# A change to a kernel

A Trainium2 kernel in Tile. Each change is traced through the code before it is run; then its result is given, and at the end why.

## The inputs

From the reference program:

~~~python
kernel_name = 'mk_adj_resnorm_d1_adj_256_054488'
def setup_inputs(seed: int = 0):
    np.random.seed(seed)
    _w = jnp.asarray
    def _rec_inputs():
        import jax
        import jax.numpy as jnp
        _gk = jax.random.key(seed)
        x = -7.109e-05 + 0.9999 * jax.random.normal(jax.random.fold_in(_gk, 1), (8, 2048, 256), jnp.float32)
        _a = jax.random.bernoulli(jax.random.fold_in(_gk, 2), 0.00390625, (2048, 2048))
        _a = jnp.logical_or(_a, jnp.swapaxes(_a, -1, -2))
        _a = jnp.logical_or(_a, jnp.eye(2048, dtype=bool))
        adj = _a.astype(jnp.int32)
        return x, adj
    x, adj = _rec_inputs()
    def _L0_gnn_setup():
        import jax, jax.numpy as jnp
        import numpy as np
        EPS = 1e-05
        def _layernorm(x, g, b):
            mu = jnp.mean(x, axis=-1, keepdims=True)
            var = jnp.mean(jnp.square(x - mu), axis=-1, keepdims=True)
            return (x - mu) * jax.lax.rsqrt(var + EPS) * g + b
        key = jax.random.key(seed)
        ks = jax.random.split(key, 8)
        F, N, C, H = (4096, 64, 256, 8)
        x = jax.random.normal(ks[0], (F, N, C), dtype=jnp.float32)
        adj = jax.random.randint(ks[1], (N, N), 0, 2, dtype=jnp.int32)
        adj = jnp.maximum(adj, jnp.eye(N, dtype=jnp.int32))
        s = 1.0 / np.sqrt(C)
        w_qkv = jax.random.normal(ks[2], (C, 3 * C), dtype=jnp.float32) * s
        w1 = jax.random.normal(ks[3], (C, C), dtype=jnp.float32) * s
        b1 = jnp.zeros((C,), dtype=jnp.float32)
        w2 = jax.random.normal(ks[4], (C, C), dtype=jnp.float32) * s
        b2 = jnp.zeros((C,), dtype=jnp.float32)
        ln1_g = jnp.ones((C,), jnp.float32)
        ln1_b = jnp.zeros((C,), jnp.float32)
        ln2_g = jnp.ones((C,), jnp.float32)
        ln2_b = jnp.zeros((C,), jnp.float32)
        return {'x': x, 'adj': adj, 'w_qkv': w_qkv, 'ln1_g': ln1_g, 'ln1_b': ln1_b, 'ln2_g': ln2_g, 'ln2_b': ln2_b, 'w1': w1, 'b1': b1, 'w2': w2, 'b2': b2}
    _L0_gnn_all = _L0_gnn_setup()
    _L0_gnn_in = {k: v for k, v in _L0_gnn_all.items() if k in ('w_qkv', 'ln1_g', 'ln1_b', 'ln2_g', 'ln2_b', 'w1', 'b1', 'w2', 'b2', )}
    del _L0_gnn_all
    return {
        "x": x,
        "adj": adj,
        "L0_gnn_w_qkv": _L0_gnn_in["w_qkv"],
        "L0_gnn_ln1_g": _L0_gnn_in["ln1_g"],
        "L0_gnn_ln1_b": _L0_gnn_in["ln1_b"],
        "L0_gnn_ln2_g": _L0_gnn_in["ln2_g"],
        "L0_gnn_ln2_b": _L0_gnn_in["ln2_b"],
        "L0_gnn_w1": _L0_gnn_in["w1"],
        "L0_gnn_b1": _L0_gnn_in["b1"],
        "L0_gnn_w2": _L0_gnn_in["w2"],
        "L0_gnn_b2": _L0_gnn_in["b2"],
    }
~~~

## The kernel

This version passes the check below.

~~~python
import math
from collections import deque
from contextlib import ExitStack
import concourse.bass as bass
import concourse.tile as tile
from concourse import mybir
from concourse._compat import with_exitstack
from concourse.masks import make_identity
F32 = mybir.dt.float32
BF16 = mybir.dt.bfloat16
I32 = mybir.dt.int32
F8 = mybir.dt.float8e5
AF = mybir.ActivationFunctionType
ALU = mybir.AluOpType
AX = mybir.AxisListType
P = 128
H = 8
D = 32
CH = 512
EPS = 1e-5
RS_MIN = 1e-19
RS_MAX = 1e25
MASKED = -57344.0
BIG = 2.0 ** 64
LOWEST = -3.0e38
def stats(nc, small, t, mhalf):
    st = small.tile([P, nc.vector.BN_STATS_DIM], F32, name="st")
    nc.vector.bn_stats(st, t)
    mv = small.tile([P, nc.vector.BN_AGGR_DIM], F32, name="mv")
    nc.vector.bn_aggr(mv, st)
    rs = small.tile([P, 1], F32, name="rs")
    nc.gpsimd.tensor_scalar(rs, mv[:, 1:2], EPS, 1.0, op0=ALU.add, op1=ALU.mult)
    nc.gpsimd.tensor_tensor(rs, rs, mhalf, ALU.pow)
    return mv, rs
def normalize(nc, dst, t, mv, rs):
    nc.vector.tensor_scalar(dst, t, mv[:, 0:1], rs, op0=ALU.subtract, op1=ALU.mult)
@with_exitstack
def fast_path(ctx, tc, cst, x, adj, out, RS):
    nc = tc.nc
    F, N, C = x.shape
    NT, NCK, TPC, MB = N // P, N // CH, CH // P, N // P
    mkp = ctx.enter_context(tc.tile_pool(name="mkp", bufs=1))
    ld = ctx.enter_context(tc.tile_pool(name="ld", bufs=5))
    kp = ctx.enter_context(tc.tile_pool(name="kp", bufs=NCK + 1))
    qp = ctx.enter_context(tc.tile_pool(name="qp", bufs=NCK + 1))
    vp = ctx.enter_context(tc.tile_pool(name="vp", bufs=NCK + 1))
    pp = ctx.enter_context(tc.tile_pool(name="pp", bufs=6))
    ap = ctx.enter_context(tc.tile_pool(name="ap", bufs=1))
    work = ctx.enter_context(tc.tile_pool(name="work", bufs=1))
    op = ctx.enter_context(tc.tile_pool(name="op", bufs=1))
    small = ctx.enter_context(tc.tile_pool(name="small", bufs=6))
    ps_s = ctx.enter_context(tc.tile_pool(name="ps_s", bufs=3, space=bass.MemoryType.PSUM))
    ps_o = ctx.enter_context(tc.tile_pool(name="ps_o", bufs=1, space=bass.MemoryType.PSUM))
    ps_d = ctx.enter_context(tc.tile_pool(name="ps_d", bufs=1, space=bass.MemoryType.PSUM))
    ctx.enter_context(tc.manual_schedule())
    ident, identb, wqkv, w1s, w2s = cst["ident"], cst["identb"], cst["wqkv"], cst["w1s"], cst["w2s"]
    def load_x(f, c):
        t = ld.tile([P, TPC, C], F32, name="in")
        nc.sync.dma_start(t, x[f, c * CH:(c + 1) * CH, :].rearrange("(j p) c -> p j c", p=P))
        return t
    mask = mkp.tile([P, MB, N], F8, name="mask")
    def turn_mask(qc, mc):
        cv = ld.tile([P, TPC, CH], BF16, name="in")
        for half in range(2):
            t = ld.tile([P, 2, CH], I32, name="in")
            q0 = qc * CH + half * 2 * P
            nc.sync.dma_start(t, adj[q0:q0 + 2 * P, mc * CH:(mc + 1) * CH].rearrange("(j p) m -> p j m", p=P))
            nc.vector.tensor_scalar(cv[:, 2 * half:2 * half + 2, :], t, 0.0, MASKED, op0=ALU.is_le, op1=ALU.mult)
        yield
        yield
        ps = ps_s.tile([P, TPC, CH], BF16, name="s")
        for r in range(TPC):
            for j in range(TPC):
                nc.tensor.transpose(ps[:, r, j * P:(j + 1) * P], cv[:, j, r * P:(r + 1) * P], identb)
        nc.scalar.copy(mask[:, mc * TPC:(mc + 1) * TPC, qc * CH:(qc + 1) * CH], ps, saturate=False)
        yield
    QT, KT, V = {}, {}, {}
    def project(f, c):
        xc = load_x(f, c)
        yield
        xT = work.tile([P, 2, CH], F32, name="turned")
        ps = ps_s.tile([P, 2, CH], F32, name="s")
        for a in range(2):
            for j in range(TPC):
                nc.tensor.transpose(ps[:, a, j * P:(j + 1) * P], xc[:, j, a * P:(a + 1) * P], ident)
        nc.scalar.copy(xT, ps)
        yield
        for store, pool, name, k0 in ((KT, kp, "kT", C), (QT, qp, "qT", 0)):
            ps = ps_s.tile([P, 2, CH], F32, name="s")
            for g in range(2):
                for a in range(2):
                    nc.tensor.matmul(ps[:, g, :], wqkv[:, a, k0 + g * P:k0 + (g + 1) * P], xT[:, a, :],
                                     start=(a == 0), stop=(a == 1))
            store[f, c] = pool.tile([P, 2, CH], F32, name=name)
            nc.scalar.copy(store[f, c], ps)
            yield
        ps = ps_s.tile([P, 2, CH], F32, name="s")
        psv = ps.rearrange("p a (b c) -> p (a b) c", c=C)
        for j in range(TPC):
            for a in range(2):
                nc.tensor.matmul(psv[:, j, :], xT[:, a, j * P:(j + 1) * P], wqkv[:, a, 2 * C:],
                                 start=(a == 0), stop=(a == 1))
        V[f, c] = vp.tile([P, TPC, C], F32, name="v")
        nc.scalar.copy(V[f, c], psv)
        yield
    PT, O, DEN, OT, DT, ACC = {}, {}, {}, {}, {}, {}
    def scores(item):
        f, qc, g, mb = item
        pt = PT[item] = pp.tile([P, 4, CH], F32, name="p")
        ps2 = [ps_s.tile([P, 2, CH], F32, name="s") for _ in range(2)]
        for half in (1, 0):
            for j in range(2):
                r = D * (2 * half + j)
                nc.tensor.matmul(ps2[half][:, j, :], KT[f, mb // TPC][r:r + D, g, (mb % TPC) * P:(mb % TPC + 1) * P],
                                 QT[f, qc][r:r + D, g, :], start=True, stop=True)
        for half, ps in enumerate(ps2):
            nc.vector.tensor_tensor(pt[:, 2 * half:2 * half + 2, :], ps,
                                    mask[:, mb, qc * CH:(qc + 1) * CH][:, None, :].to_broadcast([P, 2, CH]), ALU.add)
        nc.scalar.activation(pt, pt, AF.Exp, scale=1.0 / math.sqrt(D))
    POOLED = (0, 1, 4, 7, 10)
    MOVED = (2, 5, 8, 11)
    ALONE = [m for m in range(MB) if m not in POOLED + MOVED]
    LAST = MB - 1
    def values(item):
        f, qc, g, mb = item
        grp = (f, qc, g)
        if mb == 0:
            O[grp] = ps_o.tile([P, CH], F32, name="o")
            DEN[grp] = ps_d.tile([P, CH], F32, name="den")
        pt = PT[item]
        for h in range(4):
            r = D * h
            nc.tensor.matmul(O[grp][r:r + D, :], V[f, mb // TPC][:, mb % TPC, g * P + r:g * P + r + D], pt[:, h, :],
                             start=(mb == 0), stop=(mb == LAST))
        if mb == POOLED[1]:
            ACC[grp] = ap.tile([P, 4, CH], F32, name="acc")
            nc.gpsimd.tensor_tensor(ACC[grp], PT.pop((f, qc, g, POOLED[0])), PT.pop(item), ALU.add)
        elif mb in POOLED[2:]:
            nc.gpsimd.tensor_tensor(ACC[grp], ACC[grp], PT.pop(item), ALU.add)
        elif mb in MOVED[1:]:
            nc.gpsimd.dma_start(PT[f, qc, g, MOVED[0]], PT.pop(item), accum_op=ALU.add)
        terms = [PT.pop(item)] if mb in ALONE else []
        if mb == LAST:
            terms += [ACC.pop(grp), PT.pop((f, qc, g, MOVED[0]))]
        for n, term in enumerate(terms):
            for h in range(4):
                r = D * h
                nc.tensor.matmul(DEN[grp][r:r + D, :], cst["ones"], term[:, h, :],
                                 start=(mb == ALONE[0]), stop=(n == 2))
        if mb == LAST:
            OT[grp] = op.tile([P, CH], F32, name=f"oT{g}")
            nc.scalar.copy(OT[grp], O.pop(grp))
            DT[grp] = op.tile([P, CH], F32, name=f"dT{g}")
            nc.scalar.copy(DT[grp], DEN.pop(grp))
    def norm_stats(t):
        mv = small.tile([P, TPC, nc.vector.BN_AGGR_DIM], F32, name="mv")
        for j in range(TPC):
            st = small.tile([P, nc.vector.BN_STATS_DIM], F32, name="st")
            nc.vector.bn_stats(st, t[:, j, :])
            nc.vector.bn_aggr(mv[:, j, :], st)
        rs = small.tile([P, TPC], F32, name="rs")
        nc.gpsimd.tensor_scalar(rs, mv[:, :, 1], EPS, 1.0, op0=ALU.add, op1=ALU.mult)
        nc.gpsimd.tensor_tensor(rs, rs, cst["mhalf"], ALU.pow)
        return mv, rs
    def norm(t, mv, rs):
        nb = small.tile([P, TPC], F32, name="nb")
        nc.vector.scalar_tensor_tensor(nb, mv[:, :, 0], -1.0, rs, op0=ALU.mult, op1=ALU.mult)
        for j in range(TPC):
            nc.scalar.activation(t[:, j, :], t[:, j, :], AF.Identity, bias=nb[:, j:j + 1], scale=rs[:, j:j + 1])
    def rows(v):
        return v[:, None, :].to_broadcast([P, TPC, C])
    def tail(f, qc):
        xs = load_x(f, qc)
        rs_c = RS[:, f * NCK + qc, :].rearrange("p (j h) -> p j h", h=H)
        pd = ps_s.tile([P, 2, CH], F32, name="s")
        for g in range(2):
            dT = DT.pop((f, qc, g))
            for j in range(TPC):
                nc.tensor.transpose(pd[:, g, j * P:(j + 1) * P], dT[:, j * P:(j + 1) * P], ident)
        for g in range(2):
            nc.vector.reciprocal(rs_c[:, :, 4 * g:4 * g + 4], pd[:, g, :].rearrange("p (j c) -> p j c", c=P)[:, :, ::D])
        yield
        po = ps_s.tile([P, 2, CH], F32, name="s")
        pov = po.rearrange("p a (b c) -> p (a b) c", c=C)
        for g in range(2):
            oT = OT.pop((f, qc, g))
            for j in range(TPC):
                nc.tensor.transpose(pov[:, j, g * P:(g + 1) * P], oT[:, j * P:(j + 1) * P], ident)
        y = work.tile([P, TPC, C], F32, name="y")
        for j in range(TPC):
            nc.vector.tensor_tensor(y[:, j, :].rearrange("p (h d) -> p h d", d=D),
                                    pov[:, j, :].rearrange("p (h d) -> p h d", d=D),
                                    rs_c[:, j, :, None].to_broadcast([P, H, D]), ALU.mult)
        nc.gpsimd.tensor_tensor(y, y, xs, ALU.add)
        yield
        yield
        mv, rs = norm_stats(y)
        yield
        yield
        norm(y, mv, rs)
        yield
        py = ps_s.tile([P, 2, CH], F32, name="s")
        for a in range(2):
            for j in range(TPC):
                nc.tensor.transpose(py[:, a, j * P:(j + 1) * P], y[:, j, a * P:(a + 1) * P], ident)
        yT = work.tile([P, 2, CH], F32, name="turned")
        for a in range(2):
            nc.scalar.activation(yT[:, a, :], py[:, a, :], AF.Identity, bias=cst["be1c"][:, a:a + 1],
                                 scale=cst["g1c"][:, a:a + 1])
        nc.gpsimd.tensor_tensor(y, y, rows(cst["g1r"]), ALU.mult)
        nc.gpsimd.tensor_tensor(y, y, rows(cst["be1b2r"]), ALU.add)
        yield
        ph = ps_s.tile([P, 2, CH], F32, name="s")
        for d in range(2):
            for a in range(2):
                nc.tensor.matmul(ph[:, d, :], w1s[:, a, d * P:(d + 1) * P], yT[:, a, :], start=(a == 0), stop=(a == 1))
        hT = work.tile([P, 2, CH], F32, name="hT")
        for d in range(2):
            nc.scalar.activation(hT[:, d, :], ph[:, d, :], AF.Relu, bias=cst["b1s"][:, d:d + 1], scale=1.0)
        yield
        yield
        pf = ps_s.tile([P, 2, CH], F32, name="s")
        pfv = pf.rearrange("p a (b c) -> p (a b) c", c=C)
        for j in range(TPC):
            for d in range(2):
                nc.tensor.matmul(pfv[:, j, :], hT[:, d, j * P:(j + 1) * P], w2s[:, d, :], start=(d == 0), stop=(d == 1))
        z = y
        nc.vector.tensor_tensor(z, pfv, y, ALU.add)
        mv, rs = norm_stats(z)
        yield
        yield
        norm(z, mv, rs)
        nc.gpsimd.tensor_tensor(z, z, rows(cst["g2r"]), ALU.mult)
        nc.gpsimd.tensor_tensor(z, z, rows(cst["be2r"]), ALU.add)
        nc.gpsimd.tensor_tensor(z, z, xs, ALU.add)
        yield
        yield
        yield
        mv, rs = norm_stats(z)
        yield
        yield
        norm(z, mv, rs)
        nc.sync.dma_start(out[f, qc * CH:(qc + 1) * CH, :].rearrange("(j p) c -> p j c", p=P), z)
    fill = deque()
    def advance():
        while fill:
            if next(fill[0], fill) is not fill:
                return
            fill.popleft()
    def mask_ahead(qc):
        for mc in range(NCK):
            yield from turn_mask(qc, mc)
    items = [(f, qc, g, mb) for f in range(F) for qc in range(NCK) for g in range(2) for mb in range(MB)]
    LEAD = 2
    for c in range(NCK):
        for _ in project(0, c):
            pass
        for _ in turn_mask(0, c):
            pass
    for k in range(LEAD):
        scores(items[k])
    for t, item in enumerate(items):
        f, qc, g, mb = item
        if f == 0 and g == 0 and mb == 0 and qc + 1 < NCK:
            fill.append(mask_ahead(qc + 1))
        if f + 1 < F:
            if qc == NCK - 1 and g == 0 and mb == 0:
                fill.append(project(f + 1, 0))
            if qc == NCK - 1 and g == 1 and mb % TPC == 0 and mb:
                fill.append(project(f + 1, mb // TPC))
        if t + LEAD < len(items):
            nf, _, _, nmb = items[t + LEAD]
            while (nf, nmb // TPC) not in V:
                advance()
            scores(items[t + LEAD])
        values(item)
        if mb == MB - 1 and g == 1:
            fill.append(tail(f, qc))
        advance()
    while fill:
        advance()
@with_exitstack
def general_path(ctx, tc, cst, x, adj, out):
    nc = tc.nc
    F, N, C = x.shape
    NT, NCK, TPC = N // P, N // CH, CH // P
    keep = ctx.enter_context(tc.tile_pool(name="gkeep", bufs=1))
    wk = ctx.enter_context(tc.tile_pool(name="gwork", bufs=1))
    small = ctx.enter_context(tc.tile_pool(name="gsmall", bufs=2))
    psp = ctx.enter_context(tc.tile_pool(name="gps", bufs=2, space=bass.MemoryType.PSUM))
    ident = cst["ident"]
    wqkv, w1s, w2s = cst["wqkv"], cst["w1s"], cst["w2s"]
    qsel = keep.tile([P, 2], F32, name="qsel")
    for i in range(4):
        for par in range(2):
            nc.gpsimd.memset(qsel[i * D:(i + 1) * D, par:par + 1], 1.0 / math.sqrt(D) / BIG if i % 2 == par else 0.0)
    KT = keep.tile([P, 2, N], F32, name="gk")
    QT = keep.tile([P, 2, N], F32, name="gq")
    V = keep.tile([P, NT, C], F32, name="gv")
    with tc.For_i(0, F, 1) as f:
        for c in range(NCK):
            xc = wk.tile([P, TPC, C], F32, name="gx")
            nc.sync.dma_start(xc, x[bass.ds(f, 1), c * CH:(c + 1) * CH, :].rearrange("o (j p) c -> p (o j) c", p=P))
            xT = wk.tile([P, 2, CH], F32, name="gxT")
            ps = psp.tile([P, 2, CH], F32, name="g")
            for a in range(2):
                for j in range(TPC):
                    nc.tensor.transpose(ps[:, a, j * P:(j + 1) * P], xc[:, j, a * P:(a + 1) * P], ident)
            nc.scalar.copy(xT, ps)
            for dst, k0 in ((KT, C), (QT, 0)):
                ps = psp.tile([P, 2, CH], F32, name="g")
                for g in range(2):
                    for a in range(2):
                        nc.tensor.matmul(ps[:, g, :], wqkv[:, a, k0 + g * P:k0 + (g + 1) * P], xT[:, a, :],
                                         start=(a == 0), stop=(a == 1))
                nc.scalar.copy(dst[:, :, c * CH:(c + 1) * CH], ps)
            ps = psp.tile([P, 2, CH], F32, name="g")
            psv = ps.rearrange("p a (b c) -> p (a b) c", c=C)
            for j in range(TPC):
                for a in range(2):
                    nc.tensor.matmul(psv[:, j, :], xT[:, a, j * P:(j + 1) * P], wqkv[:, a, 2 * C:],
                                     start=(a == 0), stop=(a == 1))
            nc.scalar.copy(V[:, c * TPC:(c + 1) * TPC, :], psv)
        with tc.For_i(0, N, P) as n0:
            xs = wk.tile([P, C], F32, name="gxs")
            nc.sync.dma_start(xs, x[bass.ds(f, 1), bass.ds(n0, P), :].rearrange("o p c -> p (o c)"))
            ai = wk.tile([P, N], I32, name="gai")
            nc.sync.dma_start(ai, adj[bass.ds(n0, P), :])
            adjs = wk.tile([P, N], F32, name="gadj")
            nc.vector.tensor_scalar(adjs, ai, 0.0, -1.0, op0=ALU.is_le, op1=ALU.mult)
            q = wk.tile([P, 2, P], F32, name="gqn")
            nc.vector.tensor_copy(q, QT[:, :, bass.ds(n0, P)])
            qz = wk.tile([P, 2, 2, P], F32, name="gqz")
            for par in range(2):
                nc.vector.tensor_scalar(qz[:, :, par, :], q, qsel[:, par:par + 1], None, op0=ALU.mult)
            y = wk.tile([P, C], F32, name="gy")
            for h in range(H):
                g, i = divmod(h, 4)
                j, par = divmod(i, 2)
                sm = wk.tile([P, N], F32, name="gsm")
                mx = small.tile([P, NCK], F32, name="gmx")
                for mc in range(NCK):
                    ps = psp.tile([P, CH], F32, name="g")
                    nc.tensor.matmul(ps, qz[64 * j:64 * j + 64, g, par, :],
                                     KT[64 * j:64 * j + 64, g, mc * CH:(mc + 1) * CH], start=True, stop=True)
                    nc.vector.tensor_tensor_reduce(
                        out=sm[:, mc * CH:(mc + 1) * CH], in0=ps, in1=adjs[:, mc * CH:(mc + 1) * CH], scale=BIG,
                        scalar=LOWEST, op0=ALU.add, op1=ALU.max, accum_out=mx[:, mc:mc + 1])
                nb = small.tile([P, 1], F32, name="gnb")
                nc.vector.tensor_reduce(nb, mx, AX.X, ALU.max, negate=True)
                sums = small.tile([P, 1], F32, name="gsum")
                nc.scalar.activation(sm, sm, AF.Exp, bias=nb, scale=1.0, accum_out=sums)
                rsum = small.tile([P, 1], F32, name="grs")
                nc.vector.reciprocal(rsum, sums)
                o = psp.tile([P, D], F32, name="go")
                for mc in range(NCK):
                    pt = psp.tile([P, TPC, P], F32, name="g")
                    for r in range(TPC):
                        nc.tensor.transpose(pt[:, r, :], sm[:, mc * CH + r * P:mc * CH + (r + 1) * P], ident)
                    pts = wk.tile([P, TPC, P], F32, name="gpt")
                    nc.scalar.copy(pts, pt)
                    for r in range(TPC):
                        m = mc * TPC + r
                        nc.tensor.matmul(o, pts[:, r, :], V[:, m, h * D:(h + 1) * D], start=(m == 0), stop=(m == NT - 1))
                nc.vector.tensor_scalar(y[:, h * D:(h + 1) * D], o, rsum, None, op0=ALU.mult)
            nc.vector.tensor_tensor(y, y, xs, ALU.add)
            mv, rs = stats(nc, small, y, cst["mhalf"][:, 0:1])
            normalize(nc, y, y, mv, rs)
            nc.vector.tensor_tensor(y, y, cst["g1r"], ALU.mult)
            nc.vector.tensor_tensor(y, y, cst["be1r"], ALU.add)
            py = psp.tile([P, 2, P], F32, name="g")
            for a in range(2):
                nc.tensor.transpose(py[:, a, :], y[:, a * P:(a + 1) * P], ident)
            yT = wk.tile([P, 2, P], F32, name="gyT")
            nc.scalar.copy(yT, py)
            ph = psp.tile([P, 2, P], F32, name="g")
            for d in range(2):
                for a in range(2):
                    nc.tensor.matmul(ph[:, d, :], w1s[:, a, d * P:(d + 1) * P], yT[:, a, :], start=(a == 0), stop=(a == 1))
            hT = wk.tile([P, 2, P], F32, name="ghT")
            for d in range(2):
                nc.scalar.activation(hT[:, d, :], ph[:, d, :], AF.Relu, bias=cst["b1s"][:, d:d + 1], scale=1.0)
            pf = psp.tile([P, C], F32, name="g")
            for d in range(2):
                nc.tensor.matmul(pf, hT[:, d, :], w2s[:, d, :], start=(d == 0), stop=(d == 1))
            z = wk.tile([P, C], F32, name="gz")
            nc.vector.tensor_tensor(z, pf, y, ALU.add)
            nc.vector.tensor_tensor(z, z, cst["b2r"], ALU.add)
            mv, rs = stats(nc, small, z, cst["mhalf"][:, 0:1])
            normalize(nc, z, z, mv, rs)
            nc.vector.tensor_tensor(z, z, cst["g2r"], ALU.mult)
            nc.vector.tensor_tensor(z, z, cst["be2r"], ALU.add)
            nc.vector.tensor_tensor(z, z, xs, ALU.add)
            mv, rs = stats(nc, small, z, cst["mhalf"][:, 0:1])
            normalize(nc, z, z, mv, rs)
            nc.sync.dma_start(out[bass.ds(f, 1), bass.ds(n0, P), :].rearrange("o p c -> p (o c)"), z)
@with_exitstack
def kernel_body(
    ctx: ExitStack,
    tc: tile.TileContext,
    x: bass.AP,
    adj: bass.AP,
    w_qkv: bass.AP,
    ln1_g: bass.AP,
    ln1_b: bass.AP,
    ln2_g: bass.AP,
    ln2_b: bass.AP,
    w1: bass.AP,
    b1: bass.AP,
    w2: bass.AP,
    b2: bass.AP,
    out: bass.AP,
):
    nc = tc.nc
    F, N, C = x.shape
    assert C == H * D == 2 * P and N % CH == 0
    NCK, TPC = N // CH, CH // P
    const = ctx.enter_context(tc.tile_pool(name="const", bufs=1))
    cst = {}
    def weight(name, src):
        t = cst[name] = const.tile([P, 2, src.shape[1]], F32, name=name)
        nc.sync.dma_start(t, src.rearrange("(a p) k -> p a k", p=P))
    def row_of(pool, name, v):
        t = cst[name] = pool.tile([P, C], F32, name=name)
        nc.sync.dma_start(t, bass.AP(tensor=v.tensor, offset=v.offset, ap=[[0, P], [1, C]]))
    def cols_of(name, v):
        t = cst[name] = const.tile([P, 2], F32, name=name)
        nc.sync.dma_start(t, v.rearrange("(a p) -> p a", p=P))
    weight("wqkv", w_qkv)
    weight("w1s", w1)
    weight("w2s", w2)
    cols_of("b1s", b1)
    cols_of("g1c", ln1_g)
    cols_of("be1c", ln1_b)
    for name, v in (("g1r", ln1_g), ("g2r", ln2_g), ("be2r", ln2_b), ("be1b2r", ln1_b)):
        row_of(const, name, v)
    with tc.tile_pool(name="tmp", bufs=1) as tmp:
        row_of(tmp, "b2r", b2)
        nc.gpsimd.tensor_tensor(cst["be1b2r"], cst["be1b2r"], cst.pop("b2r"), ALU.add)
    cst["ident"] = const.tile([P, P], F32, name="ident")
    make_identity(nc, cst["ident"])
    cst["identb"] = const.tile([P, P], BF16, name="identb")
    nc.vector.tensor_copy(cst["identb"], cst["ident"])
    cst["ones"] = const.tile([P, D], F32, name="ones")
    nc.gpsimd.memset(cst["ones"], 1.0)
    cst["mhalf"] = const.tile([P, TPC], F32, name="mhalf")
    nc.gpsimd.memset(cst["mhalf"], -0.5)
    RS = const.tile([P, F * NCK, TPC * H], F32, name="RS")
    fast_path(tc, cst, x, adj, out, RS)
    with tc.tile_pool(name="gd", bufs=1) as gd, \
            tc.tile_pool(name="gdp", bufs=1, space=bass.MemoryType.PSUM) as gdp:
        ok = gd.tile([P, 2], F32, name="ok")
        nc.vector.tensor_reduce(ok[:, 0:1], RS.rearrange("p a b -> p (a b)"), AX.X, ALU.add)
        nc.vector.tensor_reduce(ok[:, 1:2], RS.rearrange("p a b -> p (a b)"), AX.X, ALU.min)
        nc.vector.tensor_scalar(ok[:, 0:1], ok[:, 0:1], RS_MAX, None, op0=ALU.is_le)
        nc.vector.tensor_scalar(ok[:, 1:2], ok[:, 1:2], RS_MIN, None, op0=ALU.is_ge)
        ps = gdp.tile([2, 1], F32, name="okp")
        nc.tensor.matmul(ps, ok, cst["ones"][:, 0:1], start=True, stop=True)
        n_ok = gd.tile([2, 1], F32, name="nok")
        nc.vector.tensor_copy(n_ok, ps)
        ps1 = gdp.tile([1, 1], F32, name="okq")
        nc.tensor.matmul(ps1, n_ok, cst["ones"][0:2, 0:1], start=True, stop=True)
        bad = gd.tile([1, 1], I32, name="bad")
        nc.vector.tensor_scalar(bad, ps1, 2.0 * P, None, op0=ALU.is_lt)
        flag = nc.values_load(bad[0:1, 0:1], min_val=0, max_val=1)
    with tc.If(flag > 0):
        with tc.tile_pool(name="grow", bufs=1) as grow:
            row_of(grow, "be1r", ln1_b)
            row_of(grow, "b2r", b2)
            general_path(tc, cst, x, adj, out)
_PRE = "L0_gnn_"
_INS = ["x", "adj"] + [_PRE + n for n in ("w_qkv", "ln1_g", "ln1_b", "ln2_g", "ln2_b", "w1", "b1", "w2", "b2")]
_OUTS = [((8, 2048, 256), "float32")]
def kernel(**inputs):
    import numpy as _np
    import concourse.bacc as _bacc
    import concourse.tile as _tile
    from concourse import mybir as _mybir
    from concourse.bass_utils import run_bass_kernel_spmd as _run
    nc = _bacc.Bacc("TRN2", target_bir_lowering=False, num_devices=1)
    arrays, args = {}, []
    for name in _INS:
        a = _np.ascontiguousarray(inputs[name])
        arrays[f"in_{name}_dram"] = a
        args.append(nc.dram_tensor(f"in_{name}_dram", a.shape, _mybir.dt.from_np(a.dtype), kind="ExternalInput").ap())
    for i, (shape, dtype) in enumerate(_OUTS):
        dt = _mybir.dt.from_np(_np.dtype(dtype))
        args.append(nc.dram_tensor(f"out_{i}_dram", shape, dt, kind="ExternalOutput").ap())
    with _tile.TileContext(nc) as tc:
        kernel_body(tc, *args)
    r = _run(nc, [arrays], core_ids=[0])
    return r.results[0]["out_0_dram"]
~~~

## The check

Each version is built for the chip and then run in the instruction-level simulator with its race detector on. The run must end, and the outputs must be finite and agree with the reference within bounds. A version can fail by a data race, a semaphore race, a deadlock, NaN or inf, wrong values, a read of memory that it has not written, or a refusal by the build. The simulator fills memory that was never written with NaN and refuses most reads of bytes that still belong to an earlier tile. Tile gives a tile its slot at its first write; tiles of one tag take their slots in the order in which the code first writes them, while other ready work may be reordered; a deadlock over slots is found when the kernel is built.

## Change 1, to the kernel above

~~~diff
--- before.py
+++ after.py
@@ -38,76 +38,107 @@
 def fast_path(ctx, tc, cst, x, adj, out, RS):
     nc = tc.nc
     F, N, C = x.shape
-    NT, NCK, TPC, MB = N // P, N // CH, CH // P, N // P
-    mkp = ctx.enter_context(tc.tile_pool(name="mkp", bufs=1))
-    ld = ctx.enter_context(tc.tile_pool(name="ld", bufs=5))
+    NCK, TPC, MB = N // CH, CH // P, N // P
+    dp = ctx.enter_context(tc.tile_pool(name="dp", bufs=1, space=bass.MemoryType.DRAM))
+    mkp = ctx.enter_context(tc.tile_pool(name="mkp", bufs=2))
+    ld = ctx.enter_context(tc.tile_pool(name="ld", bufs=3))
     kp = ctx.enter_context(tc.tile_pool(name="kp", bufs=NCK + 1))
     qp = ctx.enter_context(tc.tile_pool(name="qp", bufs=NCK + 1))
     vp = ctx.enter_context(tc.tile_pool(name="vp", bufs=NCK + 1))
-    pp = ctx.enter_context(tc.tile_pool(name="pp", bufs=6))
+    pp = ctx.enter_context(tc.tile_pool(name="pp", bufs=9))
     ap = ctx.enter_context(tc.tile_pool(name="ap", bufs=1))
     work = ctx.enter_context(tc.tile_pool(name="work", bufs=1))
     op = ctx.enter_context(tc.tile_pool(name="op", bufs=1))
-    small = ctx.enter_context(tc.tile_pool(name="small", bufs=6))
-    ps_s = ctx.enter_context(tc.tile_pool(name="ps_s", bufs=3, space=bass.MemoryType.PSUM))
-    ps_o = ctx.enter_context(tc.tile_pool(name="ps_o", bufs=1, space=bass.MemoryType.PSUM))
-    ps_d = ctx.enter_context(tc.tile_pool(name="ps_d", bufs=1, space=bass.MemoryType.PSUM))
+    small = ctx.enter_context(tc.tile_pool(name="small", bufs=4))
+    ps_s = [ctx.enter_context(tc.tile_pool(name=f"ps_s{i}", bufs=1, space=bass.MemoryType.PSUM)) for i in range(3)]
+    ps_x = [ctx.enter_context(tc.tile_pool(name=f"ps_x{i}", bufs=1, space=bass.MemoryType.PSUM)) for i in range(2)]
     ctx.enter_context(tc.manual_schedule())
     ident, identb, wqkv, w1s, w2s = cst["ident"], cst["identb"], cst["wqkv"], cst["w1s"], cst["w2s"]
-    def load_x(f, c):
-        t = ld.tile([P, TPC, C], F32, name="in")
-        nc.sync.dma_start(t, x[f, c * CH:(c + 1) * CH, :].rearrange("(j p) c -> p j c", p=P))
-        return t
-    mask = mkp.tile([P, MB, N], F8, name="mask")
+    state = {"pair": 0, "side": None, "turn": 0, "turned": False}
+    def score_pair():
+        i = state["pair"]
+        state["pair"] = (i + 1) % 3
+        return ps_s[i].tile([P, 2, CH], F32, name=f"s{i}")
+    def bank(dt=F32):
+        shape = [P, CH] if dt == F32 else [P, 2, CH]
+        if state["side"] is not None:
+            i = 1 - state["side"]
+            return ps_x[i].tile(shape, dt, name=f"x{i}")
+        i = state["turn"]
+        state["turn"] = (i + 1) % 5
+        pool = ps_s[i] if i < 3 else ps_x[i - 3]
+        return pool.tile(shape, dt, name=f"s{i}" if i < 3 else f"x{i - 3}")
+    MD = dp.tile([NCK, P, MB, CH], F8, name="md")
+    MK = {}
     def turn_mask(qc, mc):
+        if mc == 0:
+            MK[0, qc] = mkp.tile([P, MB, CH], F8, name="mask")
         cv = ld.tile([P, TPC, CH], BF16, name="in")
         for half in range(2):
             t = ld.tile([P, 2, CH], I32, name="in")
             q0 = qc * CH + half * 2 * P
             nc.sync.dma_start(t, adj[q0:q0 + 2 * P, mc * CH:(mc + 1) * CH].rearrange("(j p) m -> p j m", p=P))
             nc.vector.tensor_scalar(cv[:, 2 * half:2 * half + 2, :], t, 0.0, MASKED, op0=ALU.is_le, op1=ALU.mult)
-        yield
-        yield
-        ps = ps_s.tile([P, TPC, CH], BF16, name="s")
-        for r in range(TPC):
-            for j in range(TPC):
-                nc.tensor.transpose(ps[:, r, j * P:(j + 1) * P], cv[:, j, r * P:(r + 1) * P], identb)
-        nc.scalar.copy(mask[:, mc * TPC:(mc + 1) * TPC, qc * CH:(qc + 1) * CH], ps, saturate=False)
-        yield
+            yield 1
+        yield 1
+        for half in range(2):
+            ps = bank(BF16)
+            for r in range(2):
+                for j in range(TPC):
+                    rr = 2 * half + r
+                    nc.tensor.transpose(ps[:, r, j * P:(j + 1) * P], cv[:, j, rr * P:(rr + 1) * P], identb)
+            nc.scalar.copy(MK[0, qc][:, mc * TPC + 2 * half:mc * TPC + 2 * half + 2, :], ps, saturate=False)
+            yield 1
+        if mc == NCK - 1:
+            nc.sync.dma_start(MD[qc], MK[0, qc])
+    def load_mask(f, qc):
+        MK[f, qc] = mkp.tile([P, MB, CH], F8, name="mask")
+        nc.sync.dma_start(MK[f, qc], MD[qc])
     QT, KT, V = {}, {}, {}
     def project(f, c):
-        xc = load_x(f, c)
-        yield
+        xc = ld.tile([P, TPC, C], F32, name="in")
+        nc.sync.dma_start(xc, x[f, c * CH:(c + 1) * CH, :].rearrange("(j p) c -> p j c", p=P))
+        yield 3
+        while state["turned"]:
+            yield 0
+        state["turned"] = True
         xT = work.tile([P, 2, CH], F32, name="turned")
-        ps = ps_s.tile([P, 2, CH], F32, name="s")
         for a in range(2):
+            ps = bank()
             for j in range(TPC):
-                nc.tensor.transpose(ps[:, a, j * P:(j + 1) * P], xc[:, j, a * P:(a + 1) * P], ident)
-        nc.scalar.copy(xT, ps)
-        yield
+                nc.tensor.transpose(ps[:, j * P:(j + 1) * P], xc[:, j, a * P:(a + 1) * P], ident)
+            nc.scalar.copy(xT[:, a, :], ps)
+            yield 1
         for store, pool, name, k0 in ((KT, kp, "kT", C), (QT, qp, "qT", 0)):
-            ps = ps_s.tile([P, 2, CH], F32, name="s")
+            dst = pool.tile([P, 2, CH], F32, name=name)
             for g in range(2):
+                ps = bank()
                 for a in range(2):
-                    nc.tensor.matmul(ps[:, g, :], wqkv[:, a, k0 + g * P:k0 + (g + 1) * P], xT[:, a, :],
+                    nc.tensor.matmul(ps, wqkv[:, a, k0 + g * P:k0 + (g + 1) * P], xT[:, a, :],
                                      start=(a == 0), stop=(a == 1))
-            store[f, c] = pool.tile([P, 2, CH], F32, name=name)
-            nc.scalar.copy(store[f, c], ps)
-            yield
-        ps = ps_s.tile([P, 2, CH], F32, name="s")
-        psv = ps.rearrange("p a (b c) -> p (a b) c", c=C)
-        for j in range(TPC):
-            for a in range(2):
-                nc.tensor.matmul(psv[:, j, :], xT[:, a, j * P:(j + 1) * P], wqkv[:, a, 2 * C:],
-                                 start=(a == 0), stop=(a == 1))
-        V[f, c] = vp.tile([P, TPC, C], F32, name="v")
-        nc.scalar.copy(V[f, c], psv)
-        yield
-    PT, O, DEN, OT, DT, ACC = {}, {}, {}, {}, {}, {}
+                nc.scalar.copy(dst[:, g, :], ps)
+                if g == 0:
+                    yield 1
+            store[f, c] = dst
+            yield 1
+        dst = vp.tile([P, TPC, C], F32, name="v")
+        for jj in range(0, TPC, 2):
+            ps = bank()
+            for j in range(jj, jj + 2):
+                for a in range(2):
+                    nc.tensor.matmul(ps[:, (j - jj) * C:(j - jj + 1) * C], xT[:, a, j * P:(j + 1) * P],
+                                     wqkv[:, a, 2 * C:], start=(a == 0), stop=(a == 1))
+            nc.scalar.copy(dst[:, jj:jj + 2, :], ps.rearrange("p (b c) -> p b c", c=C))
+            if jj == 0:
+                yield 1
+        V[f, c] = dst
+        state["turned"] = False
+        yield 1
+    PT, O, OT, DT, ACC, RC = {}, {}, {}, {}, {}, {}
     def scores(item):
         f, qc, g, mb = item
         pt = PT[item] = pp.tile([P, 4, CH], F32, name="p")
-        ps2 = [ps_s.tile([P, 2, CH], F32, name="s") for _ in range(2)]
+        ps2 = [score_pair() for _ in range(2)]
         for half in (1, 0):
             for j in range(2):
                 r = D * (2 * half + j)
@@ -115,141 +146,154 @@
                                  QT[f, qc][r:r + D, g, :], start=True, stop=True)
         for half, ps in enumerate(ps2):
             nc.vector.tensor_tensor(pt[:, 2 * half:2 * half + 2, :], ps,
-                                    mask[:, mb, qc * CH:(qc + 1) * CH][:, None, :].to_broadcast([P, 2, CH]), ALU.add)
+                                    MK[f, qc][:, mb, None, :].to_broadcast([P, 2, CH]), ALU.add)
         nc.scalar.activation(pt, pt, AF.Exp, scale=1.0 / math.sqrt(D))
-    POOLED = (0, 1, 4, 7, 10)
-    MOVED = (2, 5, 8, 11)
-    ALONE = [m for m in range(MB) if m not in POOLED + MOVED]
     LAST = MB - 1
     def values(item):
         f, qc, g, mb = item
         grp = (f, qc, g)
         if mb == 0:
-            O[grp] = ps_o.tile([P, CH], F32, name="o")
-            DEN[grp] = ps_d.tile([P, CH], F32, name="den")
-        pt = PT[item]
+            i = state["side"]
+            O[grp] = ps_x[i].tile([P, CH], F32, name=f"x{i}")
         for h in range(4):
             r = D * h
-            nc.tensor.matmul(O[grp][r:r + D, :], V[f, mb // TPC][:, mb % TPC, g * P + r:g * P + r + D], pt[:, h, :],
+            nc.tensor.matmul(O[grp][r:r + D, :], V[f, mb // TPC][:, mb % TPC, g * P + r:g * P + r + D], PT[item][:, h, :],
                              start=(mb == 0), stop=(mb == LAST))
-        if mb == POOLED[1]:
-            ACC[grp] = ap.tile([P, 4, CH], F32, name="acc")
-            nc.gpsimd.tensor_tensor(ACC[grp], PT.pop((f, qc, g, POOLED[0])), PT.pop(item), ALU.add)
-        elif mb in POOLED[2:]:
-            nc.gpsimd.tensor_tensor(ACC[grp], ACC[grp], PT.pop(item), ALU.add)
-        elif mb in MOVED[1:]:
-            nc.gpsimd.dma_start(PT[f, qc, g, MOVED[0]], PT.pop(item), accum_op=ALU.add)
-        terms = [PT.pop(item)] if mb in ALONE else []
-        if mb == LAST:
-            terms += [ACC.pop(grp), PT.pop((f, qc, g, MOVED[0]))]
-        for n, term in enumerate(terms):
-            for h in range(4):
-                r = D * h
-                nc.tensor.matmul(DEN[grp][r:r + D, :], cst["ones"], term[:, h, :],
-                                 start=(mb == ALONE[0]), stop=(n == 2))
         if mb == LAST:
             OT[grp] = op.tile([P, CH], F32, name=f"oT{g}")
             nc.scalar.copy(OT[grp], O.pop(grp))
-            DT[grp] = op.tile([P, CH], F32, name=f"dT{g}")
-            nc.scalar.copy(DT[grp], DEN.pop(grp))
-    def norm_stats(t):
+    NPAIR = MB // 2 - 1
+    ISSUE, ADD, SUM = 2, 5, 20
+    def denominators(t):
+        def block(back):
+            return items[t - back] if 0 <= t - back < len(items) else (0, 0, 0, LAST)
+        item = block(ISSUE)
+        f, qc, g, mb = item
+        if mb % 2 == 0 and mb // 2 < NPAIR:
+            nc.gpsimd.dma_start(PT[f, qc, g, mb + 1], PT.pop(item), accum_op=ALU.add)
+        f, qc, g, mb = block(ADD)
+        grp, k = (f, qc, g), mb // 2
+        if mb % 2 == 0 and 0 < k < NPAIR:
+            pair = PT.pop((f, qc, g, mb + 1))
+            if k == 1:
+                ACC[grp] = ap.tile([P, 4, CH], F32, name="acc")
+                nc.gpsimd.tensor_tensor(ACC[grp], PT.pop((f, qc, g, 1)), pair, ALU.add)
+            else:
+                nc.gpsimd.tensor_tensor(ACC[grp], ACC[grp], pair, ALU.add)
+    def norm(t):
         mv = small.tile([P, TPC, nc.vector.BN_AGGR_DIM], F32, name="mv")
         for j in range(TPC):
             st = small.tile([P, nc.vector.BN_STATS_DIM], F32, name="st")
             nc.vector.bn_stats(st, t[:, j, :])
             nc.vector.bn_aggr(mv[:, j, :], st)
+        yield 1
         rs = small.tile([P, TPC], F32, name="rs")
         nc.gpsimd.tensor_scalar(rs, mv[:, :, 1], EPS, 1.0, op0=ALU.add, op1=ALU.mult)
         nc.gpsimd.tensor_tensor(rs, rs, cst["mhalf"], ALU.pow)
-        return mv, rs
-    def norm(t, mv, rs):
+        yield 2
         nb = small.tile([P, TPC], F32, name="nb")
         nc.vector.scalar_tensor_tensor(nb, mv[:, :, 0], -1.0, rs, op0=ALU.mult, op1=ALU.mult)
         for j in range(TPC):
             nc.scalar.activation(t[:, j, :], t[:, j, :], AF.Identity, bias=nb[:, j:j + 1], scale=rs[:, j:j + 1])
+        yield 1
     def rows(v):
         return v[:, None, :].to_broadcast([P, TPC, C])
+    def denominator(f, qc, g):
+        grp = (f, qc, g)
+        terms = [PT.pop((f, qc, g, LAST - 1)), PT.pop((f, qc, g, LAST)), ACC.pop(grp)]
+        ps = bank()
+        for n, term in enumerate(terms):
+            for h in range(4):
+                r = D * h
+                nc.tensor.matmul(ps[r:r + D, :], cst["ones"], term[:, h, :], start=(n == 0), stop=(n == 2))
+        dT = op.tile([P, CH], F32, name="dT")
+        nc.scalar.copy(dT, ps)
+        yield 1
+        ps = bank()
+        for j in range(TPC):
+            nc.tensor.transpose(ps[:, j * P:(j + 1) * P], dT[:, j * P:(j + 1) * P], ident)
+        if g == 0:
+            RC[f, qc] = op.tile([P, TPC, H], F32, name="rc")
+        rc = RC[f, qc]
+        nc.vector.reciprocal(rc[:, :, 4 * g:4 * g + 4], ps.rearrange("p (j c) -> p j c", c=P)[:, :, ::D])
+        if g == 0:
+            return
+        start(items.index((f, qc, g, LAST)) + SUM - MB + 3, tail(f, qc))
+        rcf = rc.rearrange("p j h -> p (j h)")
+        nc.vector.tensor_tensor(RS[:, 0, :], RS[:, 0, :], rcf, ALU.add)
+        nc.vector.tensor_tensor(RS[:, 1, :], RS[:, 1, :], rcf, ALU.min)
     def tail(f, qc):
-        xs = load_x(f, qc)
-        rs_c = RS[:, f * NCK + qc, :].rearrange("p (j h) -> p j h", h=H)
-        pd = ps_s.tile([P, 2, CH], F32, name="s")
-        for g in range(2):
-            dT = DT.pop((f, qc, g))
+        rc = RC.pop((f, qc))
+        xin = x[f, qc * CH:(qc + 1) * CH, :].rearrange("(j p) c -> p j c", p=P)
+        y = work.tile([P, TPC, C], F32, name="y")
+        for gg in range(2):
+            oT = OT.pop((f, qc, gg))
+            ps = bank()
             for j in range(TPC):
-                nc.tensor.transpose(pd[:, g, j * P:(j + 1) * P], dT[:, j * P:(j + 1) * P], ident)
-        for g in range(2):
-            nc.vector.reciprocal(rs_c[:, :, 4 * g:4 * g + 4], pd[:, g, :].rearrange("p (j c) -> p j c", c=P)[:, :, ::D])
-        yield
-        po = ps_s.tile([P, 2, CH], F32, name="s")
-        pov = po.rearrange("p a (b c) -> p (a b) c", c=C)
-        for g in range(2):
-            oT = OT.pop((f, qc, g))
-            for j in range(TPC):
-                nc.tensor.transpose(pov[:, j, g * P:(g + 1) * P], oT[:, j * P:(j + 1) * P], ident)
-        y = work.tile([P, TPC, C], F32, name="y")
-        for j in range(TPC):
-            nc.vector.tensor_tensor(y[:, j, :].rearrange("p (h d) -> p h d", d=D),
-                                    pov[:, j, :].rearrange("p (h d) -> p h d", d=D),
-                                    rs_c[:, j, :, None].to_broadcast([P, H, D]), ALU.mult)
-        nc.gpsimd.tensor_tensor(y, y, xs, ALU.add)
-        yield
-        yield
-        mv, rs = norm_stats(y)
-        yield
-        yield
-        norm(y, mv, rs)
-        yield
-        py = ps_s.tile([P, 2, CH], F32, name="s")
-        for a in range(2):
-            for j in range(TPC):
-                nc.tensor.transpose(py[:, a, j * P:(j + 1) * P], y[:, j, a * P:(a + 1) * P], ident)
+                nc.tensor.transpose(ps[:, j * P:(j + 1) * P], oT[:, j * P:(j + 1) * P], ident)
+            nc.vector.tensor_tensor(y[:, :, gg * P:(gg + 1) * P].rearrange("p j (h d) -> p j h d", d=D),
+                                    ps.rearrange("p (j h d) -> p j h d", h=4, d=D),
+                                    rc[:, :, 4 * gg:4 * gg + 4, None].to_broadcast([P, TPC, 4, D]), ALU.mult)
+            yield 1
+        nc.gpsimd.dma_start(y, xin, accum_op=ALU.add)
+        yield 3
+        yield from norm(y)
+        while state["turned"]:
+            yield 0
+        state["turned"] = True
         yT = work.tile([P, 2, CH], F32, name="turned")
         for a in range(2):
-            nc.scalar.activation(yT[:, a, :], py[:, a, :], AF.Identity, bias=cst["be1c"][:, a:a + 1],
-                                 scale=cst["g1c"][:, a:a + 1])
+            ps = bank()
+            for j in range(TPC):
+                nc.tensor.transpose(ps[:, j * P:(j + 1) * P], y[:, j, a * P:(a + 1) * P], ident)
+            nc.scalar.activation(yT[:, a, :], ps, AF.Identity, bias=cst["be1c"][:, a:a + 1], scale=cst["g1c"][:, a:a + 1])
+            yield 1
         nc.gpsimd.tensor_tensor(y, y, rows(cst["g1r"]), ALU.mult)
         nc.gpsimd.tensor_tensor(y, y, rows(cst["be1b2r"]), ALU.add)
-        yield
-        ph = ps_s.tile([P, 2, CH], F32, name="s")
-        for d in range(2):
-            for a in range(2):
-                nc.tensor.matmul(ph[:, d, :], w1s[:, a, d * P:(d + 1) * P], yT[:, a, :], start=(a == 0), stop=(a == 1))
         hT = work.tile([P, 2, CH], F32, name="hT")
         for d in range(2):
-            nc.scalar.activation(hT[:, d, :], ph[:, d, :], AF.Relu, bias=cst["b1s"][:, d:d + 1], scale=1.0)
-        yield
-        yield
-        pf = ps_s.tile([P, 2, CH], F32, name="s")
-        pfv = pf.rearrange("p a (b c) -> p (a b) c", c=C)
-        for j in range(TPC):
-            for d in range(2):
-                nc.tensor.matmul(pfv[:, j, :], hT[:, d, j * P:(j + 1) * P], w2s[:, d, :], start=(d == 0), stop=(d == 1))
+            ps = bank()
+            for a in range(2):
+                nc.tensor.matmul(ps, w1s[:, a, d * P:(d + 1) * P], yT[:, a, :], start=(a == 0), stop=(a == 1))
+            nc.scalar.activation(hT[:, d, :], ps, AF.Relu, bias=cst["b1s"][:, d:d + 1], scale=1.0)
+            yield 1
+        state["turned"] = False
         z = y
-        nc.vector.tensor_tensor(z, pfv, y, ALU.add)
-        mv, rs = norm_stats(z)
-        yield
-        yield
-        norm(z, mv, rs)
+        for jj in range(0, TPC, 2):
+            ps = bank()
+            for j in range(jj, jj + 2):
+                for d in range(2):
+                    nc.tensor.matmul(ps[:, (j - jj) * C:(j - jj + 1) * C], hT[:, d, j * P:(j + 1) * P], w2s[:, d, :],
+                                     start=(d == 0), stop=(d == 1))
+            nc.vector.tensor_tensor(z[:, jj:jj + 2, :], ps.rearrange("p (b c) -> p b c", c=C), z[:, jj:jj + 2, :], ALU.add)
+            yield 1
+        yield from norm(z)
         nc.gpsimd.tensor_tensor(z, z, rows(cst["g2r"]), ALU.mult)
         nc.gpsimd.tensor_tensor(z, z, rows(cst["be2r"]), ALU.add)
-        nc.gpsimd.tensor_tensor(z, z, xs, ALU.add)
-        yield
-        yield
-        yield
-        mv, rs = norm_stats(z)
-        yield
-        yield
-        norm(z, mv, rs)
+        nc.gpsimd.dma_start(z, xin, accum_op=ALU.add)
+        yield 5
+        yield from norm(z)
         nc.sync.dma_start(out[f, qc * CH:(qc + 1) * CH, :].rearrange("(j p) c -> p j c", p=P), z)
-    fill = deque()
-    def advance():
-        while fill:
-            if next(fill[0], fill) is not fill:
+    fill = []
+    def start(t, gen, urgent=False):
+        fill.insert(0 if urgent else len(fill), [t, gen])
+    def run(e, t):
+        wait = next(e[1], None)
+        if wait is None:
+            fill.remove(e)
+        else:
+            e[0] = t + wait
+        return wait != 0
+    def advance(t):
+        for e in list(fill):
+            if e[0] <= t and run(e, t):
                 return
-            fill.popleft()
     def mask_ahead(qc):
         for mc in range(NCK):
             yield from turn_mask(qc, mc)
+    def projections(f, c0, c1):
+        for c in range(c0, c1):
+            yield from project(f, c)
     items = [(f, qc, g, mb) for f in range(F) for qc in range(NCK) for g in range(2) for mb in range(MB)]
     LEAD = 2
     for c in range(NCK):
@@ -257,28 +301,42 @@
             pass
         for _ in turn_mask(0, c):
             pass
+    state["side"] = 0
     for k in range(LEAD):
         scores(items[k])
-    for t, item in enumerate(items):
-        f, qc, g, mb = item
+    for t, (f, qc, g, mb) in enumerate(items):
+        if mb == 0 and t:
+            state["side"] = 1 - state["side"]
         if f == 0 and g == 0 and mb == 0 and qc + 1 < NCK:
-            fill.append(mask_ahead(qc + 1))
-        if f + 1 < F:
-            if qc == NCK - 1 and g == 0 and mb == 0:
-                fill.append(project(f + 1, 0))
-            if qc == NCK - 1 and g == 1 and mb % TPC == 0 and mb:
-                fill.append(project(f + 1, mb // TPC))
+            start(t, mask_ahead(qc + 1))
+        if g == 1 and mb == 0 and (f or qc == NCK - 1) and (f + 1 < F or qc + 1 < NCK):
+            load_mask(f + (qc + 1) // NCK, (qc + 1) % NCK)
+        if f + 1 < F and qc == NCK - 1:
+            if g == 0 and mb == 0:
+                start(t, projections(f + 1, 0, 1))
+            if g == 1 and mb % TPC == 0 and mb:
+                start(t, projections(f + 1, mb // TPC, mb // TPC + 1))
+        if mb:
+            advance(t)
+            if mb % 2:
+                advance(t)
         if t + LEAD < len(items):
             nf, _, _, nmb = items[t + LEAD]
+            t0 = t
             while (nf, nmb // TPC) not in V:
-                advance()
+                advance(t0)
+                t0 += 1
             scores(items[t + LEAD])
-        values(item)
-        if mb == MB - 1 and g == 1:
-            fill.append(tail(f, qc))
-        advance()
+        values(items[t])
+        denominators(t)
+        if mb == LAST:
+            start(t + SUM - MB + 1, denominator(f, qc, g), urgent=True)
+    t = len(items)
+    for i in range(ADD):
+        denominators(t + i)
     while fill:
-        advance()
+        t += 1
+        advance(t)
 @with_exitstack
 def general_path(ctx, tc, cst, x, adj, out):
     nc = tc.nc
@@ -445,13 +503,15 @@
     nc.gpsimd.memset(cst["ones"], 1.0)
     cst["mhalf"] = const.tile([P, TPC], F32, name="mhalf")
     nc.gpsimd.memset(cst["mhalf"], -0.5)
-    RS = const.tile([P, F * NCK, TPC * H], F32, name="RS")
+    RS = const.tile([P, 2, TPC * H], F32, name="RS")
+    nc.gpsimd.memset(RS[:, 0, :], 0.0)
+    nc.gpsimd.memset(RS[:, 1, :], 1.0)
     fast_path(tc, cst, x, adj, out, RS)
     with tc.tile_pool(name="gd", bufs=1) as gd, \
             tc.tile_pool(name="gdp", bufs=1, space=bass.MemoryType.PSUM) as gdp:
         ok = gd.tile([P, 2], F32, name="ok")
-        nc.vector.tensor_reduce(ok[:, 0:1], RS.rearrange("p a b -> p (a b)"), AX.X, ALU.add)
-        nc.vector.tensor_reduce(ok[:, 1:2], RS.rearrange("p a b -> p (a b)"), AX.X, ALU.min)
+        nc.vector.tensor_reduce(ok[:, 0:1], RS[:, 0, :], AX.X, ALU.add)
+        nc.vector.tensor_reduce(ok[:, 1:2], RS[:, 1, :], AX.X, ALU.min)
         nc.vector.tensor_scalar(ok[:, 0:1], ok[:, 0:1], RS_MAX, None, op0=ALU.is_le)
         nc.vector.tensor_scalar(ok[:, 1:2], ok[:, 1:2], RS_MIN, None, op0=ALU.is_ge)
         ps = gdp.tile([2, 1], F32, name="okp")
~~~

### Trace

1. Diff inventory.
- Pools: `mkp` goes to 2 slots of [P,16,512] F8, `ld` from 5 to 3, `pp` from 6 to 9, `small` from 6 to 4. A DRAM pool `dp` is new.
- PSUM: tags `s0..s2` and `x0`, `x1` with one slot each, handed out by `score_pair`, `bank` and `values`.
- `turn_mask` and `load_mask`: the mask is built per qc, stored to `MD`, and reloaded.
- `project`: single-bank pieces, guarded by `state["turned"]`.
- `values`, `denominators`, `denominator`: pairs are summed by DMA, then in `ACC`. Tags `dT` and `rc` are new.
- `tail`: `y` (work, one slot) is accumulated from `x` by DMA.
- Scheduler: `fill` becomes a timed list, and several generators can interleave.
- `RS` becomes [P,2,32], with memsets to 0 and 1.

2. PSUM space. Three score tiles of 4096 B make 6 banks, and two x tiles of 2048 B make 2, for 8 in total. A BF16 [P,2,512] tile is 2048 B. Each matmul output stays within one 512-column bank. `O` holds x{side} while `bank()` uses x{1-side}. The flip at mb==0 follows `nc.scalar.copy(OT[grp], O.pop(grp))`. The fit is exact.

3. SBUF space in bytes: masks 16384, ld 12288, k/q/v 3·20480=61440, p 73728, acc 8192, work 12288, op 6272, const about 15600, small about 512. The sum is about 206700 against about 212,800, so it fits.

4. Are 9 `p` slots enough? Even mb frees at t+2 (DMA issued), its odd partner at even+5, item 1 at 7, items 14 and 15 at group+20. Before `scores(20)` at t=18 the live items are 14..19, 7 with the new one. At t=22, live are 17,19,20,21,22,23 plus 24, again 7. The count stays under 9.

5. Could the accumulate change a tile before its value matmul reads it? The DMA for even mb is written in `denominators(t)` at t=mb+2. `values` of mb+1 was written at t=mb+1, so that reader comes first, and Tile tracks the write-after-read. mb 12 is added at 17, and `denominator` reads `ACC` at 20. mb 14 and 15 are separate terms. All 16 blocks are counted once.

6. Guard values. `RS[:,0,:]` starts at 0 and is summed. `RS[:,1,:]` starts at 1 and takes minima, which still exposes anything below RS_MIN. Both memsets precede the reads. The DRAM mask `MD[qc]` is stored after the last piece, and the first reload is for (1,0) at t=112, after mask 0 was stored in the prologue. `MD` is a Tile tile, so the dependency is tracked.

7. Mask slots: `MK[0,2]` is first written at t=37, after the scores of qc 0 (last at t=29) are in the code. `MK[0,3]` is complete near t=91, before `scores(items[96])` at t=94. No problem there.

8. A remaining one-slot tag is `y`. Can two tails interleave? `turned` guards only `xT`/`yT`; no flag guards `y`. Slots per t, where the loop `while (nf, nmb // TPC) not in V` adds none: none at mb=0, one advance at even mb, two at odd mb, at most one step per generator per t because the waits are at least 1.

9. Run by hand. `mask_ahead(2)` starts at t=32 with 21 `next` calls (5 yields × 4, plus the end). The denominator of t=31 takes 36 and 37 and appends `tail(0,0)` with time 31+20-16+3=38. Mask steps fall at 33,34,35, 37..47 (14 so far), 49,50,51 (17), 53,54,55,56 (21). The g=0 denominator takes 52 and 53.

10. `tail(0,0)` stands behind that mask, so it gets only the second advance at odd t: 39 (gg0), 41 (gg1), 43 (DMA, `yield 3`), 47 (stats), 49 (`rs`, wait 2), 51 (`nb`), 55 (a=0). After that: 57 (a=1), 58, 59 (d), 60, 61 (jj), 62 (stats), 63 (`rs`, due 65), 65 (`nb`), 66 (`nc.gpsimd.dma_start(z, xin, accum_op=ALU.add)`, `yield 5`, due 71), 71 (stats), 72 (`rs`, due 74). Still to come are 74 (`nb` and Identity activations) and 75 (store).

11. Meanwhile `mask_ahead(3)` joins at 64, and the denominator of t=63 takes 68 and 69, appending `tail(0,1)` with time 70. The list is [tail(0,0), mask 3, tail(0,1)]. At 70 the mask runs; at 71, tail(0,0) and the mask; at 72, tail(0,0). At t=73 (mb=9, two advances) tail(0,0) is due only at 74, the mask takes the first, and the second reaches `tail(0,1)`.

12. That step creates a new `y` and writes it with `nc.vector.tensor_tensor(y[:, :, gg * P:...` on VectorE. The only slot still belongs to the first `y`, whose `norm` activations and final `nc.sync.dma_start(out...` come later in the code. Those activations need `nb`, from a VectorE `scalar_tensor_tensor` written at 74, behind the blocked multiply.

13. Could the queue pass it? The Trainium skill's page "VectorE: DVE Perf Modes" does not give VectorE a reorder window; "TensorE: Matmul & The Clock Gate" states that VectorE is strict FIFO with depth 8. So the multiply waits for the first `y`, the first `y` waits for `nb`, and `nb` waits behind the multiply. Only moving the ready `nb` ahead while scheduling could break this. The region is under `tc.manual_schedule()`, whose definition is not printed; its name and the hand-placed yields point to code order.

14. Is the collision data-dependent? No: t, `fill` and waits are all Python values fixed at build. At the end of each frame but the last, projections add steps ahead of tails and squeeze them further. Uncontended, a tail spans about 28 to 30 of the 32 items, so the margin is very thin.

15. Other one-slot tags: `oT0` of (0,0) is read at 39, rewritten at 47. `rc` of (0,0) is last read at 41, rewritten at 53. `dT` is read one step after its write. These hold.

16. Weighing: spaces, sums and ownership of PSUM hold. The fault met first is the circular wait over the single `y` slot at t=73, fixed by the code order. The forecast is a deadlock, likely found at build; the doubt is whether scheduling would move the ready `nb` ahead.

Verdict before the run: it deadlocks (chance of passing: 23 in 100).

### Result

The version deadlocked.

~~~text
DeadlockException: Deadlock detected!
Tile y_2015 (needed by I-2021, InstTensorTensor from kernel.py::234) is waiting for a slot of tag 'y' (without tag= or offset=, a tile's tag is its name) of pool 'work' (bufs=1); all of that tag's slots are held by y_1234.
Tile s0_2045 (needed by I-2046, InstMatmult from kernel.py::145) is waiting for a slot of tag 's0' (without tag= or offset=, a tile's tag is its name) of pool 'ps_s0' (bufs=1); all of that tag's slots are held by s0_2023.
If the tiles on a line above must be live at the same time, raise bufs= for their tag or give some of them another tag.
  line 549, in kernel: with _tile.TileContext(nc) as tc:
~~~

## Trying a fix

Steps 11 and 12 found it: `y_2015` is the second tail's tile, `I-2021` its VectorE multiply, and `y_1234` the unfinished first tail's, in `work` (bufs=1). The waits of `s0_2045` on `s0_2023` likely follow from VectorE being blocked. Two interleaved tails need two `y` slots.

~~~diff
--- before.py
+++ after.py
@@ -49,4 +49,5 @@
     ap = ctx.enter_context(tc.tile_pool(name="ap", bufs=1))
     work = ctx.enter_context(tc.tile_pool(name="work", bufs=1))
+    yp = ctx.enter_context(tc.tile_pool(name="yp", bufs=2))
     op = ctx.enter_context(tc.tile_pool(name="op", bufs=1))
     small = ctx.enter_context(tc.tile_pool(name="small", bufs=4))
@@ -226,5 +227,5 @@
         rc = RC.pop((f, qc))
         xin = x[f, qc * CH:(qc + 1) * CH, :].rearrange("(j p) c -> p j c", p=P)
-        y = work.tile([P, TPC, C], F32, name="y")
+        y = yp.tile([P, TPC, C], F32, name="y")
         for gg in range(2):
             oT = OT.pop((f, qc, gg))
~~~

The second tail takes the free `y` slot at t=73, and the first stores at 75. Recounting later frames, projections included, never finds three tails open; the `oT`, `rc` and `ACC` reads stay ahead of their rewrites. SBUF grows by 4096 bytes, from about 206720 to 210816 of about 212,800. What remains is a hidden race or deadlock elsewhere in the large change, so a pass is likely but not certain. Chance of passing: 80 in 100.

The patched version passed the check.

The run confirms that two `y` slots clear the build and that no other fault stops the check; the patched version was not run on a chip. The patch cures the fault and keeps the interleaving, for 4096 bytes more per partition. No run tested the recounted later frames step by step. A flag held from a tail's start to its store would keep two tails from holding `y` at once, costing that overlap.

## Why change 1 failed

The deciding rule, from code and message together, is that, where `tc.manual_schedule()` fixes the engines' order, neither a one-slot tile's remaining users nor anything they wait for may stand behind the next tile's first write on the same engine. Here the remaining users are the ScalarE activations and the store, and what stands behind the write on VectorE is the `scalar_tensor_tensor` that makes their `nb`. In the original passing kernel the deque ran `fill[0]` to its end before the next generator, which protected `y`; the timed list can pass over a tail that is not yet due and open the next one.

On a chip. The build stops while the instructions are being ordered, so no program exists and nothing reaches a chip.

The trace in hindsight. The forecast was right. Steps 11 and 12 decided it, and a recount gives the same collision at t=73 and the same tag.

Step 8 is false in "because the waits are at least 1": `project` and `tail` also contain `while state["turned"]: yield 0`, which leaves the entry due at the same t. No such poll occurs between t=32 and t=73, so the hand count stands.

Step 13 rested on the unprinted `tc.manual_schedule()` and read code order from its name. The result settles that doubt: the build did not move `nb` ahead. The space sums and the slot counts for `p` and the masks recount correctly. The patched version passed, so the check found no second fault behind the first.

To carry over. When a run-to-completion work queue becomes a timed list of interleaved generators, list every tag each generator holds across a yield, with its slots. Where the open generators can need more slots than the tag has, check that a flag or the schedule keeps the next first write from coming ahead, on its engine, of a remaining use of the held tile or of anything that use waits for, or give the tag a slot for each generator that can be open.
